# Second set of X input buffers in the dense stage, with loads issued two steps ahead

A Trainium2 kernel in raw Bass, reviewed for correctness before it was run.

## The reference

~~~python
import numpy as np
import jax
import jax.numpy as jnp
def _softmax(x, axis=-1):
    return jax.nn.softmax(x, axis=axis)
def _gelu(x):
    return jax.nn.gelu(x, approximate=True)
def _silu(x):
    return jax.nn.silu(x)
def _sigmoid(x):
    return jax.nn.sigmoid(x)
def _layernorm(x, axis=-1, eps=1e-05):
    m = jnp.mean(x, axis=axis, keepdims=True)
    v = jnp.var(x, axis=axis, keepdims=True)
    return (x - m) / jnp.sqrt(v + eps)
def _scatter_add(tgt, idx, src, axis=0):
    return tgt.at[idx].add(src)
def _segment_sum(src, seg, n):
    return jax.ops.segment_sum(src, seg, n)
kernel_name = 'mk_gnn_resnorm_d4_gnn_r64_f66bf6'
def setup_inputs(seed: int=0):
    np.random.seed(seed)
    _w = jnp.asarray
    def _rec_inputs():
        import jax
        import jax.numpy as jnp
        _gk = jax.random.key(seed)
        x = 0.0007147 + 1 * jax.random.normal(jax.random.fold_in(_gk, 1), (100000, 64), jnp.float32)
        src = jax.random.randint(jax.random.fold_in(_gk, 2), (25000,), 0, 100000, jnp.int32)
        dst = jax.random.randint(jax.random.fold_in(_gk, 3), (25000,), 0, 100000, jnp.int32)
        _o = jnp.argsort(dst, stable=True)
        src = src[_o]
        dst = dst[_o]
        edge_attr_3 = 0.00117183 + 1.0004 * jax.random.normal(jax.random.fold_in(_gk, 12), (25000, 3), jnp.float32)
        return (x, src, dst, edge_attr_3)
    x, src, dst, edge_attr_3 = _rec_inputs()
    def _L0_gnn_setup():
        import jax, jax.numpy as jnp
        import numpy as np
        M = 50000
        E = 12500
        C_IN = 64
        C_OUT = 64
        DIM = 3
        RADIUS = 1.0
        EPS = 1e-05
        def layer_norm(x, g, b):
            mu = jnp.mean(x, axis=-1, keepdims=True)
            var = jnp.mean((x - mu) ** 2, axis=-1, keepdims=True)
            return (x - mu) * jax.lax.rsqrt(var + EPS) * g + b
        key = jax.random.key(seed)
        ks = jax.random.split(key, 12)
        inv = 1.0 / np.sqrt(C_OUT)
        return {'source': jax.random.randint(ks[0], (E,), 0, M), 'target': jax.random.randint(ks[1], (E,), 0, M), 'features': jax.random.normal(ks[2], (M, C_IN), dtype=jnp.float32), 'hood_coords': jax.random.normal(ks[3], (E, DIM), dtype=jnp.float32), 'Wd1': jax.random.normal(ks[4], (DIM, C_OUT), dtype=jnp.float32) / np.sqrt(DIM), 'bd1': jnp.zeros((C_OUT,), jnp.float32), 'g1': jnp.ones((C_OUT,), jnp.float32), 'b1': jnp.zeros((C_OUT,), jnp.float32), 'Wd2': jax.random.normal(ks[5], (C_OUT, C_OUT), dtype=jnp.float32) * inv, 'bd2': jnp.zeros((C_OUT,), jnp.float32), 'g2': jnp.ones((C_OUT,), jnp.float32), 'b2': jnp.zeros((C_OUT,), jnp.float32), 'W1': jax.random.normal(ks[6], (C_IN, C_OUT), dtype=jnp.float32) / np.sqrt(C_IN), 'W2': jax.random.normal(ks[7], (C_IN, C_OUT), dtype=jnp.float32) / np.sqrt(C_IN), 'W3': jax.random.normal(ks[8], (C_IN, C_OUT), dtype=jnp.float32) / np.sqrt(C_IN)}
    _L0_gnn_all = _L0_gnn_setup()
    _L0_gnn_in = {k: v for k, v in _L0_gnn_all.items() if k in ('Wd1', 'bd1', 'g1', 'b1', 'Wd2', 'bd2', 'g2', 'b2', 'W1', 'W2', 'W3')}
    del _L0_gnn_all
    def _L1_gnn_setup():
        import jax, jax.numpy as jnp
        import numpy as np
        N_NODES = 100000
        N_EDGES = 15625
        D = 64
        BN_EPS = 1e-05
        L2_EPS = 1e-12
        key = jax.random.key(seed)
        ks = jax.random.split(key, 7)
        scale = 1.0 / np.sqrt(D)
        x = jax.random.normal(ks[0], (N_NODES, D), dtype=jnp.float32)
        edge_index = jax.random.randint(ks[1], (2, N_EDGES), 0, N_NODES, dtype=jnp.int64)
        W_l = jax.random.normal(ks[2], (D, D), dtype=jnp.float32) * scale
        W_r = jax.random.normal(ks[3], (D, D), dtype=jnp.float32) * scale
        b = jnp.zeros((D,), dtype=jnp.float32)
        gamma = jnp.ones((D,), dtype=jnp.float32)
        beta = jnp.zeros((D,), dtype=jnp.float32)
        return {'x': x, 'W_l': W_l, 'W_r': W_r, 'b': b, 'gamma': gamma, 'beta': beta, 'edge_index': edge_index}
    _L1_gnn_all = _L1_gnn_setup()
    _L1_gnn_in = {k: v for k, v in _L1_gnn_all.items() if k in ('W_l', 'W_r', 'b', 'gamma', 'beta')}
    del _L1_gnn_all
    def _L2_gnn_setup():
        import jax, jax.numpy as jnp
        import numpy as np
        N_NODES = 100000
        N_EDGES = 25000
        INPUT_DIM = 64
        H_DIM = 1
        key = jax.random.key(seed)
        k_h, k_src, k_dst, k_w, k_b = jax.random.split(key, 5)
        h = jax.random.normal(k_h, (N_NODES, INPUT_DIM), dtype=jnp.float32)
        src = jax.random.randint(k_src, (N_EDGES,), 0, N_NODES, dtype=jnp.int32)
        dst = jax.random.randint(k_dst, (N_EDGES,), 0, N_NODES, dtype=jnp.int32)
        W = jax.random.normal(k_w, (H_DIM, 2 * INPUT_DIM), dtype=jnp.float32) * 0.1
        b = jax.random.normal(k_b, (H_DIM,), dtype=jnp.float32) * 0.1
        return {'h': h, 'src': src, 'dst': dst, 'W': W, 'b': b}
    _L2_gnn_all = _L2_gnn_setup()
    _L2_gnn_in = {k: v for k, v in _L2_gnn_all.items() if k in ('W', 'b')}
    del _L2_gnn_all
    def _L3_gnn_setup():
        import jax, jax.numpy as jnp
        import numpy as np
        N_NODES = 100000
        N_EDGES = 25000
        N_FEATS = 64
        HID1 = 128
        HID2 = 128
        def _gcn_conv(x, src, dst, norm, W, b, n_nodes):
            h = x @ W.T
            msg = h[src] * norm[:, None]
            out = jax.ops.segment_sum(msg, dst, num_segments=n_nodes)
            return out + b
        key = jax.random.key(seed)
        ks = jax.random.split(key, 8)
        x = jax.random.normal(ks[0], (N_NODES, N_FEATS), dtype=jnp.float32)
        edge_index = jax.random.randint(ks[1], (2, N_EDGES), 0, N_NODES, dtype=jnp.int64)
        W1 = jax.random.normal(ks[2], (HID1, N_FEATS), dtype=jnp.float32) * (1.0 / np.sqrt(N_FEATS))
        b1 = jnp.zeros((HID1,), dtype=jnp.float32)
        W2 = jax.random.normal(ks[3], (HID2, HID1), dtype=jnp.float32) * (1.0 / np.sqrt(HID1))
        b2 = jnp.zeros((HID2,), dtype=jnp.float32)
        W3 = jax.random.normal(ks[4], (N_FEATS, HID2), dtype=jnp.float32) * (1.0 / np.sqrt(HID2))
        b3 = jnp.zeros((N_FEATS,), dtype=jnp.float32)
        return {'x': x, 'edge_index': edge_index, 'W1': W1, 'b1': b1, 'W2': W2, 'b2': b2, 'W3': W3, 'b3': b3}
    _L3_gnn_all = _L3_gnn_setup()
    _L3_gnn_in = {k: v for k, v in _L3_gnn_all.items() if k in ('W1', 'b1', 'W2', 'b2', 'W3', 'b3')}
    del _L3_gnn_all
    return {'x': x, 'src': src, 'dst': dst, 'edge_attr_3': edge_attr_3, 'L0_gnn_Wd1': _L0_gnn_in['Wd1'], 'L0_gnn_bd1': _L0_gnn_in['bd1'], 'L0_gnn_g1': _L0_gnn_in['g1'], 'L0_gnn_b1': _L0_gnn_in['b1'], 'L0_gnn_Wd2': _L0_gnn_in['Wd2'], 'L0_gnn_bd2': _L0_gnn_in['bd2'], 'L0_gnn_g2': _L0_gnn_in['g2'], 'L0_gnn_b2': _L0_gnn_in['b2'], 'L0_gnn_W1': _L0_gnn_in['W1'], 'L0_gnn_W2': _L0_gnn_in['W2'], 'L0_gnn_W3': _L0_gnn_in['W3'], 'L1_gnn_W_l': _L1_gnn_in['W_l'], 'L1_gnn_W_r': _L1_gnn_in['W_r'], 'L1_gnn_b': _L1_gnn_in['b'], 'L1_gnn_gamma': _L1_gnn_in['gamma'], 'L1_gnn_beta': _L1_gnn_in['beta'], 'L2_gnn_W': _L2_gnn_in['W'], 'L2_gnn_b': _L2_gnn_in['b'], 'L3_gnn_W1': _L3_gnn_in['W1'], 'L3_gnn_b1': _L3_gnn_in['b1'], 'L3_gnn_W2': _L3_gnn_in['W2'], 'L3_gnn_b2': _L3_gnn_in['b2'], 'L3_gnn_W3': _L3_gnn_in['W3'], 'L3_gnn_b3': _L3_gnn_in['b3']}
def reference(x, src, dst, edge_attr_3, L0_gnn_Wd1, L0_gnn_bd1, L0_gnn_g1, L0_gnn_b1, L0_gnn_Wd2, L0_gnn_bd2, L0_gnn_g2, L0_gnn_b2, L0_gnn_W1, L0_gnn_W2, L0_gnn_W3, L1_gnn_W_l, L1_gnn_W_r, L1_gnn_b, L1_gnn_gamma, L1_gnn_beta, L2_gnn_W, L2_gnn_b, L3_gnn_W1, L3_gnn_b1, L3_gnn_W2, L3_gnn_b2, L3_gnn_W3, L3_gnn_b3):
    import jax
    import jax.numpy as jnp
    def _L0_gnn_ref(source, target, features, hood_coords, Wd1, bd1, g1, b1, Wd2, bd2, g2, b2, W1, W2, W3):
        import jax, jax.numpy as jnp
        import numpy as np
        M = 50000
        E = 12500
        C_IN = 64
        C_OUT = 64
        DIM = 3
        RADIUS = 1.0
        EPS = 1e-05
        def layer_norm(x, g, b):
            mu = jnp.mean(x, axis=-1, keepdims=True)
            var = jnp.mean((x - mu) ** 2, axis=-1, keepdims=True)
            return (x - mu) * jax.lax.rsqrt(var + EPS) * g + b
        m = features.shape[0]
        x = hood_coords / RADIUS
        d = jax.nn.gelu(layer_norm(x @ Wd1 + bd1, g1, b1), approximate=False)
        d = jax.nn.gelu(layer_norm(d @ Wd2 + bd2, g2, b2), approximate=False)
        w1 = features @ W1
        w2 = features @ W2
        w3 = features @ W3
        logits = w1[target] - w2[source] + d
        seg_max = jax.ops.segment_max(logits, target, num_segments=m)
        seg_max = jnp.where(jnp.isfinite(seg_max), seg_max, 0.0)
        e = jnp.exp(logits - seg_max[target])
        denom = jax.ops.segment_sum(e, target, num_segments=m)
        a = e / denom[target]
        out = jax.ops.segment_sum(a * (w3[source] + d), target, num_segments=m)
        return out
    def _L1_gnn_ref(x, W_l, W_r, b, gamma, beta, edge_index):
        import jax, jax.numpy as jnp
        import numpy as np
        N_NODES = 100000
        N_EDGES = 15625
        D = 64
        BN_EPS = 1e-05
        L2_EPS = 1e-12
        src, dst = (edge_index[0], edge_index[1])
        n = x.shape[0]
        msgs = x[src]
        summed = jax.ops.segment_sum(msgs, dst, num_segments=n)
        deg = jax.ops.segment_sum(jnp.ones_like(src, dtype=x.dtype), dst, num_segments=n)
        agg = summed / jnp.maximum(deg, 1.0)[:, None]
        h = agg @ W_l + x @ W_r + b
        mu = jnp.mean(h, axis=0)
        var = jnp.mean(jnp.square(h - mu), axis=0)
        h = (h - mu) * jax.lax.rsqrt(var + BN_EPS) * gamma + beta
        h = jax.nn.relu(h)
        norm = jnp.maximum(jnp.sqrt(jnp.sum(jnp.square(h), axis=-1, keepdims=True)), L2_EPS)
        return h / norm
    def _L2_gnn_ref(h, src, dst, W, b):
        import jax, jax.numpy as jnp
        import numpy as np
        N_NODES = 100000
        N_EDGES = 25000
        INPUT_DIM = 64
        H_DIM = 1
        n = h.shape[0]
        x = jnp.concatenate([h[src], h[dst]], axis=-1)
        e = jax.nn.leaky_relu(x @ W.T + b)
        e_max = jax.ops.segment_max(e, dst, num_segments=n)
        e_exp = jnp.exp(e - e_max[dst])
        e_sum = jax.ops.segment_sum(e_exp, dst, num_segments=n)
        alpha = e_exp / e_sum[dst]
        out = jax.ops.segment_sum(h[src] * alpha, dst, num_segments=n)
        return out
    def _L3_gnn_ref(x, edge_index, W1, b1, W2, b2, W3, b3):
        import jax, jax.numpy as jnp
        import numpy as np
        N_NODES = 100000
        N_EDGES = 25000
        N_FEATS = 64
        HID1 = 128
        HID2 = 128
        def _gcn_conv(x, src, dst, norm, W, b, n_nodes):
            h = x @ W.T
            msg = h[src] * norm[:, None]
            out = jax.ops.segment_sum(msg, dst, num_segments=n_nodes)
            return out + b
        n = x.shape[0]
        loop = jnp.arange(n, dtype=edge_index.dtype)
        src = jnp.concatenate([edge_index[0], loop])
        dst = jnp.concatenate([edge_index[1], loop])
        deg = jax.ops.segment_sum(jnp.ones(dst.shape, dtype=x.dtype), dst, num_segments=n)
        dinv = jnp.where(deg > 0, jax.lax.rsqrt(deg), 0.0)
        norm = dinv[src] * dinv[dst]
        h = jax.nn.relu(_gcn_conv(x, src, dst, norm, W1, b1, n))
        h = jax.nn.relu(_gcn_conv(h, src, dst, norm, W2, b2, n))
        h = _gcn_conv(h, src, dst, norm, W3, b3, n)
        return jax.nn.softmax(h, axis=1)
    edge_index = jnp.stack([src, dst])
    x = _layernorm(x + _L0_gnn_ref(src, dst, x, edge_attr_3, L0_gnn_Wd1, L0_gnn_bd1, L0_gnn_g1, L0_gnn_b1, L0_gnn_Wd2, L0_gnn_bd2, L0_gnn_g2, L0_gnn_b2, L0_gnn_W1, L0_gnn_W2, L0_gnn_W3), axis=-1)
    x = _layernorm(x + _L1_gnn_ref(x, L1_gnn_W_l, L1_gnn_W_r, L1_gnn_b, L1_gnn_gamma, L1_gnn_beta, edge_index), axis=-1)
    x = _layernorm(x + _L2_gnn_ref(x, src, dst, L2_gnn_W, L2_gnn_b), axis=-1)
    x = _layernorm(x + _L3_gnn_ref(x, edge_index, L3_gnn_W1, L3_gnn_b1, L3_gnn_W2, L3_gnn_b2, L3_gnn_W3, L3_gnn_b3), axis=-1)
    return x
_drawn_inputs = setup_inputs
def setup_inputs(seed=0):
    import zlib
    import numpy as np
    out = dict(_drawn_inputs(seed))
    spreads = {'L0_gnn_bd1': (0.0, 0.1),
     'L0_gnn_g1': (1.0, 0.2),
     'L0_gnn_b1': (0.0, 0.447),
     'L0_gnn_bd2': (0.0, 0.296),
     'L0_gnn_g2': (1.0, 0.2),
     'L0_gnn_b2': (0.0, 0.458),
     'L1_gnn_b': (0.0, 2.0),
     'L1_gnn_gamma': (1.0, 0.592),
     'L1_gnn_beta': (0.0, 0.54),
     'L3_gnn_b1': (0.0, 0.8),
     'L3_gnn_b2': (0.0, 2.0),
     'L3_gnn_b3': (0.0, 2.0)}
    factors = {'L0_gnn_W1': 64.0, 'L3_gnn_W1': 8.0, 'L3_gnn_W2': 8.0, 'L3_gnn_W3': 6.828}
    for name, (base, spread) in spreads.items():
        noise = np.random.default_rng([zlib.crc32(name.encode()), seed]).standard_normal(out[name].shape)
        drawn = base * np.exp(spread * noise) if base else spread * noise
        out[name] = jnp.asarray(drawn.astype(out[name].dtype))
    for name, factor in factors.items():
        out[name] = (out[name] * factor).astype(out[name].dtype)
    return out
~~~

## The kernel before

This version passed the check below.

Parts that the change does not touch are left out, as marked.

~~~python
import math
import concourse.bass as bass
from concourse import mybir
from contextlib import ExitStack
F32 = mybir.dt.float32
I32 = mybir.dt.int32
BF16 = mybir.dt.bfloat16
ALU = mybir.AluOpType
ACT = mybir.ActivationFunctionType
AX = mybir.AxisListType.X
N = 100000
E = 25000
C = 64
H = 128
P = 128
CT = 4
CE = CT * P
ITERS = -(-E // (2 * CE))
EP = ITERS * 2 * CE
NT = EP // P
ST = 10
NODE_ROWS = 8
DN = P * NODE_ROWS
D_FULL = N // DN
D_REST = (N - D_FULL * DN) // NODE_ROWS
D_ITERS = D_FULL // 2
NONE = 1 << 20
EPS = 1e-5
BIG = 1e30
LN_EXP = "natural_log_exp_and_others"
class Plan:
    def __init__(self, nc, ctx):
        self.nc, self.ctx = nc, ctx
    def sb(self, name, shape, dt=F32):
        return self.ctx.enter_context(self.nc.sbuf_tensor(name, shape, dt))
    def dram(self, name, shape, dt=F32):
        return self.nc.dram_tensor(name, shape, dt, kind="Internal").ap()
class Stage:
# ... lines 39 to 44 left out
    def sb(self, name, shape, dt=F32):
        return self.ctx.enter_context(self.nc.sbuf_tensor(f"{self.name}_{name}", shape, dt))
    def ps(self, name, shape, dt=F32):
        return self.ctx.enter_context(self.nc.psum_tensor(f"{self.name}_{name}", shape, dt))
    def sem(self, name):
        s = self.nc.alloc_semaphore(f"{self.name}_{name}")
# ... lines 51 to 128 left out
def index_stage(nc, k, a):
    Q = NT // 2
# ... lines 131 to 242 left out
def mlp_and_gram_stage(nc, k, a):
    with Stage(nc, "mg") as g:
# ... lines 245 to 264 left out
        X = [g.sb(f"x{b}", [P, NODE_ROWS * C]) for b in range(2)]
        Y = [g.sb(f"y{b}", [P, NODE_ROWS * C]) for b in range(2)]
        Q = [g.sb(f"sq{b}", [P, NODE_ROWS * C]) for b in range(2)]
# ... lines 268 to 273 left out
        with nc.Block() as block:
# ... lines 275 to 316 left out
            def _(sp):
# ... lines 318 to 330 left out
                def load(j, b, parts, used=True):
                    if used:
                        sp.wait_ge(d["cen"], last_of(j - 1, b))
                    sp.dma_start(X[b][0:parts, :], node_rows(a["x"], 2 * j + b, parts)).then_inc(x_in[b], 16)
                def store(j, b, parts):
                    sp.wait_ge(d["norm"], last_of(j, b))
                    sp.dma_start(node_rows(k.x1, 2 * j + b, parts), Y[b][0:parts, :]).then_inc(x1_out[b], 16)
                load(0, 0, P, used=False)
                load(0, 1, P, used=False)
# ... lines 340 to 354 left out
            def _(pe):
# ... lines 356 to 386 left out
                with pe.Fori(0, ITERS) as j:
                    for b in range(2):
                        turn(j, b, 2)
                def gram(j, b, parts, first=False, last=False):
                    pe.wait_ge(d["norm"], last_of(j, b))
                    for n in range(NODE_ROWS):
# ... lines 393 to 459 left out
            def _(dve):
# ... lines 461 to 494 left out
                def norm(j, sizes):
                    for b in range(2):
                        dve.wait_ge(x_in[b], 16 * j + 16)
                        v.tensor_reduce(out=st[b][0:sizes[b], 0, :], in_=groups(X[b][0:sizes[b], :], NODE_ROWS),
                                        op=ALU.add, axis=AX).then_inc(d["sum"], 1)
# ... lines 500 to 522 left out
                v.tensor_copy(k.gram[0:C, P:P + 1], pG[:, C:C + 1])
def node_rows(ap, chunk, parts):
    v = ap[bass.ds(chunk * DN, parts * NODE_ROWS)]
    return v.rearrange("(p n) f -> p (n f)", n=NODE_ROWS)
def attention_stage(nc, k, a):
    with Stage(nc, "at") as g:
        pairs = lambda name, shape, dt=F32: [g.sb(f"{name}{b}", shape, dt) for b in range(2)]
        idx = pairs("idx", [P, 2 * CT], I32)
        G = pairs("G", [P, 2 * CT * C])
        W = pairs("W", [P, 2 * CT * C])
        V = pairs("V", [P, CE])
        XF = pairs("XF", [P, CE])
        anew = pairs("anew", [P, CE])
        L = pairs("L", [P, CE])
        M = pairs("M", [P, CE + 1])
        A = pairs("A", [P, CE])
        S = pairs("S", [P, CE])
        Y = pairs("Y", [P, 2 * CT * C])
        Q = pairs("Q", [P, 2 * CT * C])
        Z = pairs("Z", [P, CT * C])
        R = pairs("R", [P, CT * C])
# ... lines 544 to 557 left out
        with nc.Block() as block:
# ... lines 559 to 582 left out
            def _(sp):
                def load(j, used=True):
# ... lines 585 to 589 left out
                    for b in range(2):
                        sp.wait_ge(got[b], 32 * CT * j + 32 * CT)
                        if used:
                            sp.wait_ge(e["added"], last_of(j - 1, b))
                        sp.dma_start(W[b][:, :], G[b][:, :]).then_inc(copied[b], 16)
                def store(j):
                    for b in range(2):
                        sp.wait_ge(e["norm"], last_of(j, b))
# ... lines 598 to 683 left out
            def _(dve):
# ... lines 685 to 689 left out
                with dve.Fori(0, ITERS) as j:
# ... lines 691 to 752 left out
                    for b in range(2):
                        dve.wait_ge(e["ratio"], last_of(j, b))
                        v.tensor_tensor(groups(Z[b][:, :], CT), groups(Z[b][:, :], CT),
                                        W[b][:, :].rearrange("p (t w c) -> p t w c", t=CT, w=2)[:, :, 1, :],
                                        ALU.add).then_inc(e["added"], 1)
                    for b in range(2):
                        dve.wait_ge(e["added"], last_of(j, b))
                        v.tensor_reduce(out=zt[b][:, 0, :], in_=groups(Z[b][:, :], CT), op=ALU.add, axis=AX)\
                            .then_inc(e["zsum"], 1)
# ... lines 762 to 792 left out
def mean_stage(nc, k):
    with Stage(nc, "me") as g:
# ... lines 795 to 797 left out
        W = pairs("W", [P, CE])
        S = pairs("S", [P, CE])
        X = pairs("X", [P, CE])
        XM = pairs("XM", [P, CE])
# ... lines 802 to 810 left out
        with nc.Block() as block:
# ... lines 812 to 815 left out
            def _(sp):
# ... lines 817 to 827 left out
                def take(j, used=True):
                    for b in range(2):
# ... lines 830 to 832 left out
                        sp.dma_start(ends(W[b])[:, :, 0, :], groups(landing[b][:, :], CT)).then_inc(copied[b], 16)
                def store(j):
                    for b in range(2):
                        sp.wait_ge(e["mean"], last_of(j, b))
# ... lines 837 to 984 left out
def update_stage(nc, k):
    Q2 = NT // 2
    with Stage(nc, "up") as g:
        pairs = lambda name, shape, dt=F32: [g.sb(f"{name}{b}", shape, dt) for b in range(2)]
        X = pairs("X", [P, CE])
        R = pairs("R", [P, CT * C])
        XF = pairs("XF", [P, CE])
        RF = pairs("RF", [P, CE // 2])
        U = pairs("U", [P, 2 * CT * C])
        Q = pairs("Q", [P, 2 * CT * C])
        T = pairs("T", [P, CT * C])
# ... lines 996 to 1007 left out
        with nc.Block() as block:
            @block.sync
            def _(sp):
                def load(j, used=True):
                    for b in range(2):
                        if used:
                            sp.wait_ge(e["added"], last_of(j - 1, b))
                        i = 2 * j + b
                        sp.dma_start(ends(X[b])[:, :, 0, :], one(by_chunk(k.d1), i)).then_inc(x_in[b], 16)
                        sp.dma_start(ends(X[b])[:, :, 1, :], one(by_chunk(k.agg), i)).then_inc(x_in[b], 16)
                        sp.dma_start(groups(R[b][:, :], CT), one(by_chunk(k.s1), i)).then_inc(x_in[b], 16)
                def store(j):
                    for b in range(2):
                        sp.wait_ge(e["norm"], last_of(j, b))
# ... lines 1022 to 1036 left out
            def _(pe):
                t = nc.tensor
                with pe.Fori(0, ITERS) as j:
                    for b in range(2):
                        pe.wait_ge(x_in[b], 48 * j + 48)
                        pe.wait_ge(e["flat"], 2 * j)
                        for n in range(CT):
                            t.transpose(pX[b][:, n * P:n * P + P], X[b][:, n * P:n * P + P], k.ident[:, :])
                        for n in range(CT // 2):
                            i = t.transpose(pR[b][:, n * P:n * P + P], R[b][:, n * P:n * P + P], k.ident[:, :])
# ... lines 1047 to 1060 left out
                for n, src in enumerate((dot, k.dinv)):
                    for h in range(2):
                        i = t.transpose(pX[n][0:Q2, h * P:h * P + P],
                                        src[:, :].rearrange("p (q h) -> p h q", h=2)[:, h, :], k.ident[:, :])
                i.then_inc(e["tail_pe"], 1)
# ... lines 1066 to 1073 left out
            def _(act):
                s = nc.scalar
                s.preload_act_table_set(LN_EXP)
                with act.Fori(0, ITERS) as j:
                    for b in range(2):
                        act.wait_ge(e["turned"], last_of(j, b))
                        act.wait_ge(e["product"], 2 * j)
                        s.activation(XF[b][:, :], pX[b][:, :], ACT.Copy)
                        s.activation(RF[b][:, :], pR[b][:, :], ACT.Copy).then_inc(e["flat"], 1)
                    for b in range(2):
# ... lines 1084 to 1108 left out
            def _(dve):
                v = nc.vector
                U8 = lambda b: groups(U[b][:, :], 2 * CT)
                with dve.Fori(0, ITERS) as j:
# ... lines 1113 to 1122 left out
                    for b in range(2):
                        dve.wait_ge(e["scaled"], last_of(j, b))
                        v.tensor_tensor(U8(b)[:, 0:CT, :], U8(b)[:, 0:CT, :], ends(X[b])[:, :, 0, :], ALU.add)
                        v.tensor_tensor(U8(b)[:, CT:2 * CT, :], U8(b)[:, CT:2 * CT, :], groups(R[b][:, :], CT), ALU.add)\
                            .then_inc(e["added"], 1)
                    for b in range(2):
                        dve.wait_ge(e["added"], last_of(j, b))
                        v.tensor_reduce(out=st[b][:, 2, :], in_=U8(b), op=ALU.add, axis=AX).then_inc(e["sum"], 1)
                    for b in range(2):
# ... lines 1132 to 1155 left out
                dve.wait_ge(e["tail_pe"], 1)
                v.tensor_copy(dvq[:, :], pX[1][0:Q2, 0:2 * P]).then_inc(e["tail"], 1)
                v.tensor_tensor(dq[:, :], pX[0][0:Q2, 0:2 * P], k.lastq[:, :], ALU.mult).then_inc(e["tail"], 1)
                dve.wait_ge(e["tail"], 3)
                v.tensor_tensor_scan(left(cum[:, :]), left(more[:, :]), left(zero[:, :]), 1.0, ALU.mult, ALU.add)\
# ... lines 1161 to 1177 left out
def attention2_stage(nc, k):
    with Stage(nc, "a2") as g:
# ... lines 1180 to 1182 left out
        W = pairs("W", [P, CE])
        D = pairs("D", [P, CT * C])
        AD = pairs("AD", [P, CE])
        XF = pairs("XF", [P, CE])
        anew = pairs("anew", [P, CE])
        L = pairs("L", [P, CE])
        M = pairs("M", [P, CE + 1])
        A = pairs("A", [P, CE])
        S = pairs("S", [P, CE])
        Y = pairs("Y", [P, 2 * CT * C])
        Q = pairs("Q", [P, 2 * CT * C])
        T = pairs("T", [P, CT * C])
# ... lines 1195 to 1199 left out
        e = {n: g.sem(n) for n in ("staged", "passed", "starts", "turned", "ends", "own", "anew", "product", "sum1",
                                   "logits", "maxed", "shifted", "diffs", "weights", "weighed", "summed", "back",
                                   "recip", "ratio", "added", "sum", "cen", "sq", "sumsq", "ln", "dev", "norm", "over")}
        sems = dict(staged=e["staged"], passed=e["passed"], landed=landed, got=got, copied=copied)
        high = slice(C, P)
        with nc.Block() as block:
# ... lines 1206 to 1209 left out
            def _(sp):
                def load(j, used=True):
# ... lines 1212 to 1216 left out
                    for b in range(2):
                        i = 2 * j + b
                        if used:
                            sp.wait_ge(e["added"], last_of(j - 1, b))
                        sp.dma_start(groups(D[b][:, :], CT), one(by_chunk(k.d2), i)).then_inc(own_in[b], 16)
                        sp.dma_start(AD[b][:, :], row(k.att_d[bass.ds(i * CE, CE)], CE).to_broadcast([P, CE]))\
                            .then_inc(own_in[b], 16)
                    for b in range(2):
# ... lines 1225 to 1228 left out
                        sp.dma_start(ends(W[b])[:, :, 1, :], groups(landing[b][:, :], CT)).then_inc(copied[b], 16)
                def store(j):
                    for b in range(2):
                        i = 2 * j + b
# ... lines 1233 to 1241 left out
                with sp.Fori(0, ITERS - 1) as j:
                    load(j + 1)
                    store(j)
                store(ITERS - 1)
                for b in range(2):
                    sp.wait_ge(rows_out[b], 48 * ITERS)
# ... lines 1248 to 1300 left out
            def _(dve):
# ... lines 1302 to 1308 left out
                with dve.Fori(0, ITERS) as j:
# ... lines 1310 to 1348 left out
                    for b in range(2):
                        dve.wait_ge(e["ratio"], last_of(j, b))
                        v.tensor_tensor(Y8(b)[:, 0:CT, :], Y8(b)[:, 0:CT, :], groups(D[b][:, :], CT), ALU.add)\
                            .then_inc(e["added"], 1)
                    for b in range(2):
                        dve.wait_ge(e["added"], last_of(j, b))
                        dve.wait_ge(e["own"], last_of(j, b))
                        v.tensor_reduce(out=st[b][:, 0, :], in_=Y8(b), op=ALU.add, axis=AX).then_inc(e["sum"], 1)
# ... lines 1357 to 1372 left out
def gcn1_stage(nc, k):
    with Stage(nc, "g1") as g:
# ... lines 1375 to 1377 left out
        W = pairs("W", [P, CE])
        SF = pairs("SF", [C, CE])
        T = pairs("T", [P, CE])
        HS = pairs("HS", [P, CT * H])
        HD = pairs("HD", [P, CT * H])
# ... lines 1383 to 1391 left out
        with nc.Block() as block:
# ... lines 1393 to 1396 left out
            def _(sp):
                def load(j, used=True):
# ... lines 1399 to 1407 left out
                    for b in range(2):
                        sp.wait_ge(got[b], 16 * CT * j + 16 * CT)
                        sp.dma_start(ends(W[b])[:, :, 0, :], groups(landing[b][:, :], CT)).then_inc(copied[b], 16)
                def store(j):
                    for b in range(2):
                        sp.wait_ge(e["relu_s"], last_of(j, b))
# ... lines 1414 to 1418 left out
                with sp.Fori(0, ITERS - 1) as j:
                    load(j + 1)
                    store(j)
                store(ITERS - 1)
                for b in range(2):
                    sp.wait_ge(rows_out[b], 32 * ITERS)
# ... lines 1425 to 1492 left out
def gcn2_stage(nc, k):
    with Stage(nc, "g2") as g:
# ... lines 1495 to 1497 left out
        W = pairs("W", [P, CT * H])
        D = pairs("D", [P, CT * H])
        DR = pairs("DR", [P, CE])
        WF = pairs("WF", [P, CE])
        DF = pairs("DF", [P, CE])
        S = pairs("S", [P, CE])
        HS = pairs("HS", [P, CE])
        HD = pairs("HD", [P, CE])
        Z = pairs("Z", [P, 2 * CT * C])
# ... lines 1507 to 1515 left out
        with nc.Block() as block:
# ... lines 1517 to 1520 left out
            def _(sp):
                def load(j, used=True):
# ... lines 1523 to 1535 left out
                    for b in range(2):
# ... lines 1537 to 1539 left out
                        sp.dma_start(W[b][:, :], landing[b][:, :]).then_inc(copied[b], 16)
                def store(j):
                    for b in range(2):
                        i = 2 * j + b
# ... lines 1544 to 1548 left out
                with sp.Fori(0, ITERS - 1) as j:
                    load(j + 1)
                    store(j)
                store(ITERS - 1)
                for b in range(2):
                    sp.wait_ge(rows_out[b], 32 * ITERS)
# ... lines 1555 to 1634 left out
def output_stage(nc, k, out):
    with Stage(nc, "ou") as g:
# ... lines 1637 to 1640 left out
        W = pairs("W", [P, CE])
        T = pairs("T", [P, CE])
        X3 = pairs("X3", [P, CT * C])
        O = pairs("O", [P, CT * C])
        Q = pairs("Q", [P, CT * C])
        F = pairs("F", [P, CT * C])
# ... lines 1647 to 1652 left out
        e = {n: g.sem(n) for n in ("staged", "passed", "starts", "turned", "flat", "summed", "totals", "scaled", "biased",
                                   "max", "less", "exp", "esum", "erec", "soft", "added", "sum", "cen", "sq", "sumsq",
                                   "ln", "dev", "norm", "put")}
        gp = nc.gpsimd
        with nc.Block() as block:
            @block.gpsimd
            def _(pool):
                in_tables, in_out = pool.to_reg(EP - 1), pool.to_reg(N - 1)
                def gather(j):
                    for b in range(2):
                        if not isinstance(j, int):
                            pool.wait_ge(copied[b], 16 * j)
                        gp.tensor_copy(idx[b][:, :], k.pos[:, bass.ds((2 * j + b) * CT, CT)])\
# ... lines 1666 to 1694 left out
            def _(sp):
                def load(j, used=True):
# ... lines 1697 to 1701 left out
                    for b in range(2):
# ... lines 1703 to 1706 left out
                        if used:
                            sp.wait_ge(e["added"], last_of(j - 1, b))
                        sp.dma_start(groups(X3[b][:, :], CT), one(by_chunk(k.x3), i)).then_inc(own_in[b], 16)
                    for b in range(2):
# ... lines 1711 to 1758 left out
            def _(dve):
# ... lines 1760 to 1765 left out
                with dve.Fori(0, ITERS) as j:
# ... lines 1767 to 1786 left out
                        v.tensor_tensor(O4(b), O4(b), over(st[b][:, 0, :], C), ALU.subtract).then_inc(e["less"], 1)
                    for b in range(2):
                        dve.wait_ge(e["exp"], last_of(j, b))
                        v.tensor_reduce(out=st[b][:, 1, :], in_=O4(b), op=ALU.add, axis=AX).then_inc(e["esum"], 1)
                    for b in range(2):
                        dve.wait_ge(e["esum"], last_of(j, b))
                        v.reciprocal(st[b][:, 0, :], st[b][:, 1, :]).then_inc(e["erec"], 1)
                    for b in range(2):
                        dve.wait_ge(e["erec"], last_of(j, b))
                        v.tensor_tensor(O4(b), O4(b), over(st[b][:, 0, :], C), ALU.mult).then_inc(e["soft"], 1)
                    for b in range(2):
                        dve.wait_ge(e["soft"], last_of(j, b))
                        v.tensor_tensor(O4(b), O4(b), groups(X3[b][:, :], CT), ALU.add).then_inc(e["added"], 1)
                    for b in range(2):
                        dve.wait_ge(e["added"], last_of(j, b))
                        v.tensor_reduce(out=st[b][:, 1, :], in_=O4(b), op=ALU.add, axis=AX).then_inc(e["sum"], 1)
                    for b in range(2):
                        dve.wait_ge(e["sum"], last_of(j, b))
                        v.scalar_tensor_tensor(O4(b), over(st[b][:, 1, :], C), -1.0 / C, O4(b), ALU.mult, ALU.add)\
                            .then_inc(e["cen"], 1)
                    for b in range(2):
                        dve.wait_ge(e["sq"], last_of(j, b))
                        v.tensor_reduce(out=st[b][:, 2, :], in_=groups(Q[b][:, :], CT), op=ALU.add, axis=AX)\
                            .then_inc(e["sumsq"], 1)
                    for b in range(2):
                        dve.wait_ge(e["dev"], last_of(j, b))
                        dve.wait_ge(scattered[b], 16 * CT * j)
                        v.tensor_tensor(groups(F[b][:, :], CT), O4(b), over(st[b][:, 3, :], C), ALU.mult)\
                            .then_inc(e["norm"], 1)
def reuse(eng, sem, value):
    if not (isinstance(value, int) and value == 0):
        eng.wait_ge(sem, value)
def dense_stage(nc, k, out):
    with Stage(nc, "de") as g:
        pairs = lambda name, shape, dt=F32: [g.sb(f"{name}{b}", shape, dt) for b in range(2)]
        G, F = NODE_ROWS, NODE_ROWS * C
        X = pairs("X", [P, F])
        XF = pairs("XF", [P, F])
        U = pairs("U", [P, F])
        Q = pairs("Q", [P, F])
        X3 = [pairs(f"X3{w}", [P, F]) for w in range(2)]
        UF = pairs("UF", [P, F])
        H1 = pairs("H1", [P, 2, F])
        H2 = pairs("H2", [P, 2, F])
        ZF = pairs("ZF", [P, F])
        O = pairs("O", [P, F])
        R = pairs("R", [P, F])
        st = pairs("st", [P, 9, G])
        pX = [g.ps(f"pX{b}", [P, F]) for b in range(2)]
        pU = [g.ps(f"pU{b}", [P, F]) for b in range(2)]
        pH = [[g.ps(f"pH{b}{h}", [P, F]) for h in range(2)] for b in range(2)]
        x_in = g.pair("x_in"); o_out = g.pair("o_out")
        e = {n: g.sem(n) for n in (
            "turned", "flat", "product", "relu", "sq", "sumsq", "clamped", "ln", "inv", "scaled", "added", "sum", "cen",
            "sq2", "sumsq2", "ln2", "dev", "norm", "turned3", "flat3", "first0", "first1", "hid0", "hid1", "second0",
            "second1", "deep0", "deep1", "third", "zflat", "back", "max", "less", "exp", "esum", "erec", "soft", "mixed",
            "sq4", "sumsq4", "ln4", "dev4", "norm4")}
        last = D_FULL // 2
        assert D_FULL % 2 == 1 and last % 2 == 0
        def sizes(q):
            return (P, D_REST) if isinstance(q, int) and q == last else (P, P)
        def schedule(eng, step):
            step(0, None, 1)
            with eng.Fori(0, last // 2 - 1) as j:
                step(2 * j + 1, 2 * j, 0)
                step(2 * j + 2, 2 * j + 1, 1)
            step(last - 1, last - 2, 0)
            step(last, last - 1, 1)
            step(None, last, 0)
        with nc.Block() as block:
            @block.sync
            def _(sp):
                def load(q):
                    for b in range(2):
                        reuse(sp, e["added"], 2 * q)
                        p = sizes(q)[b]
                        sp.dma_start(X[b][0:p, :], node_rows(k.x1, 2 * q + b, p)).then_inc(x_in[b], 16)
                def store(q):
                    for b in range(2):
                        p = sizes(q)[b]
                        sp.wait_ge(e["norm4"], last_of(q, b))
                        sp.dma_start(node_rows(out, 2 * q + b, p), O[b][0:p, :]).then_inc(o_out[b], 16)
                load(0)
                load(1)
                with sp.Fori(0, last - 2) as j:
                    load(j + 2)
                    store(j)
                load(last)
                store(last - 2)
                store(last - 1)
                store(last)
                for b in range(2):
                    sp.wait_ge(o_out[b], 16 * (last + 1))
            @block.tensor
            def _(pe):
                t = nc.tensor
                def step(q, r, w):
                    if q is not None:
                        for b, p in enumerate(sizes(q)):
                            pe.wait_ge(x_in[b], 16 * q + 16)
                            reuse(pe, e["flat"], 2 * q)
                            for n in range(G // 2):
                                i = t.transpose(pX[b][:, n * P:n * P + p], X[b][0:p, n * P:n * P + P],
                                                k.ident[0:p, 0:p])
                            i.then_inc(e["turned"], 1)
                    if r is not None:
                        for b, p in enumerate(sizes(r)):
                            pe.wait_ge(e["norm"], last_of(r, b))
                            reuse(pe, e["zflat"], 2 * r)
                            for n in range(G // 2):
                                i = t.transpose(pH[b][0][:, n * P:n * P + p], X3[w][b][0:p, n * P:n * P + P],
                                                k.ident[0:p, 0:p])
                            i.then_inc(e["turned3"], 1)
                    if q is not None:
                        for b, p in enumerate(sizes(q)):
                            pe.wait_ge(e["flat"], last_of(q, b))
                            reuse(pe, e["relu"], 2 * q)
                            t.matmul(pU[b][0:p, :], k.ones[0:1, 0:p], k.shift[:, :, :].rearrange("a n c -> a (n c)"),
                                     start=True, stop=False, skip_group_check=True)
                            for n in range(G // 2):
                                i = t.matmul(pU[b][0:p, n * P:n * P + P], XF[b][:, n * P:n * P + p], k.wbn_r[:, :],
                                             start=False, stop=n == G // 2 - 1, skip_group_check=True)
                            i.then_inc(e["product"], 1)
                    if r is not None:
                        for b in range(2):
                            pe.wait_ge(e["flat3"], last_of(r, b))
                            reuse(pe, e["less"], 2 * r)
                            for h in range(2):
                                rows = slice(h * C, h * C + C)
                                t.matmul(pH[b][h][:, :], k.w1[rows, :], UF[b][rows, :], start=True, stop=True)\
                                    .then_inc(e[f"first{h}"], 1)
                        for b in range(2):
                            for h in range(2):
                                pe.wait_ge(e[f"hid{h}"], last_of(r, b))
                                t.matmul(pH[b][h][:, :], k.w2[:, :], H1[b][:, h, :], start=True, stop=True)\
                                    .then_inc(e[f"second{h}"], 1)
                        for b in range(2):
                            for h in range(2):
                                pe.wait_ge(e[f"deep{h}"], last_of(r, b))
# ... lines 1926 to 1936 left out
            def _(act):
                s = nc.scalar
                s.preload_act_table_set(LN_EXP)
                def hidden(r, h):
                    for b in range(2):
                        act.wait_ge(e[f"first{h}"], last_of(r, b))
                        reuse(act, e[f"second{h}"], 2 * r)
                        s.activation(H1[b][:, h, :], pH[b][h][:, :], ACT.Relu, bias=k.col[:, 4:5])\
                            .then_inc(e[f"hid{h}"], 1)
                def deeper(r, h):
                    for b in range(2):
                        act.wait_ge(e[f"second{h}"], last_of(r, b))
                        reuse(act, e["third"], 2 * r)
                        s.activation(H2[b][:, h, :], pH[b][h][:, :], ACT.Relu, bias=k.col[:, 5:6])\
                            .then_inc(e[f"deep{h}"], 1)
                def step(q, r, w):
                    first = [] if q is None else [(b, slice(0, p)) for b, p in enumerate(sizes(q))]
                    second = [] if r is None else [(b, slice(0, p)) for b, p in enumerate(sizes(r))]
                    for b, p in first:
                        act.wait_ge(e["turned"], last_of(q, b))
                        reuse(act, e["product"], 2 * q)
                        s.activation(XF[b][:, :], pX[b][:, :], ACT.Copy).then_inc(e["flat"], 1)
                    for b, p in second:
                        act.wait_ge(e["turned3"], last_of(r, b))
                        reuse(act, e["first1"], 2 * r)
                        s.activation(UF[b][:, :], pH[b][0][:, :], ACT.Copy).then_inc(e["flat3"], 1)
                    for b, p in first:
                        act.wait_ge(e["product"], last_of(q, b))
                        reuse(act, e["norm"], 2 * q)
                        s.activation(U[b][p, :], pU[b][p, :], ACT.Relu).then_inc(e["relu"], 1)
                    for b, p in first:
                        act.wait_ge(e["relu"], last_of(q, b))
                        reuse(act, e["sumsq2"], 2 * q)
                        s.activation(Q[b][p, :], U[b][p, :], ACT.Square).then_inc(e["sq"], 1)
                    if r is not None:
                        hidden(r, 0)
                    for b, p in first:
                        act.wait_ge(e["clamped"], last_of(q, b))
                        s.activation(st[b][p, 1, :], st[b][p, 0, :], ACT.Ln, scale=2.0 ** 20).then_inc(e["ln"], 1)
                    for b, p in first:
                        act.wait_ge(e["ln"], last_of(q, b))
                        s.activation(st[b][p, 1, :], st[b][p, 1, :], ACT.Exp, scale=-0.5, bias=k.eps[p, 2:3])\
                            .then_inc(e["inv"], 1)
                    if r is not None:
                        hidden(r, 1)
                        deeper(r, 0)
                        deeper(r, 1)
                    for b, p in first:
                        act.wait_ge(e["cen"], last_of(q, b))
                        s.activation(Q[b][p, :], U[b][p, :], ACT.Square).then_inc(e["sq2"], 1)
                    for b, p in second:
                        act.wait_ge(e["third"], last_of(r, b))
                        reuse(act, e["back"], 2 * r)
                        s.activation(ZF[b][:, :], pH[b][0][:, :], ACT.Identity, bias=k.col[:, 6:7])\
                            .then_inc(e["zflat"], 1)
                    for b, p in first:
                        act.wait_ge(e["sumsq2"], last_of(q, b))
                        s.activation(st[b][p, 3, :], st[b][p, 3, :], ACT.Ln, scale=(1.0 + EPS) / C,
                                     bias=k.eps[p, 1:2]).then_inc(e["ln2"], 1)
                    for b, p in first:
                        act.wait_ge(e["ln2"], last_of(q, b))
                        s.activation(st[b][p, 4, :], st[b][p, 3, :], ACT.Exp, scale=-0.5).then_inc(e["dev"], 1)
                    for b, p in second:
                        act.wait_ge(e["less"], last_of(r, b))
                        s.activation(O[b][p, :], O[b][p, :], ACT.Exp).then_inc(e["exp"], 1)
                    for b, p in second:
                        act.wait_ge(e["mixed"], last_of(r, b))
                        s.activation(R[b][p, :], O[b][p, :], ACT.Square).then_inc(e["sq4"], 1)
                    for b, p in second:
                        act.wait_ge(e["sumsq4"], last_of(r, b))
                        s.activation(st[b][p, 7, :], st[b][p, 7, :], ACT.Ln, scale=1.0 / C, bias=k.eps[p, 0:1])\
                            .then_inc(e["ln4"], 1)
                    for b, p in second:
                        act.wait_ge(e["ln4"], last_of(r, b))
                        s.activation(st[b][p, 8, :], st[b][p, 7, :], ACT.Exp, scale=-0.5).then_inc(e["dev4"], 1)
                schedule(act, step)
            @block.gpsimd
            def _(pool):
                gp = nc.gpsimd
                def step(q, r, w):
                    if q is not None:
                        for b, p in enumerate(sizes(q)):
                            pool.wait_ge(e["scaled"], last_of(q, b))
                            gp.tensor_tensor(U[b][0:p, :], U[b][0:p, :], X[b][0:p, :], ALU.add)\
                                .then_inc(e["added"], 1)
                    if r is not None:
                        for b, p in enumerate(sizes(r)):
                            pool.wait_ge(e["erec"], last_of(r, b))
                            O8 = groups(O[b][0:p, :], G)
                            gp.tensor_tensor(O8, O8, over(st[b][0:p, 5, :], C), ALU.mult).then_inc(e["soft"], 1)
                schedule(pool, step)
            @block.vector
            def _(dve):
                v = nc.vector
                def step(q, r, w):
                    first = [] if q is None else [(b, slice(0, p)) for b, p in enumerate(sizes(q))]
                    second = [] if r is None else [(b, slice(0, p)) for b, p in enumerate(sizes(r))]
                    g8 = lambda t, b, p: groups(t[b][p, :], G)
                    for b, p in first:
                        dve.wait_ge(e["sq"], last_of(q, b))
                        v.tensor_reduce(out=st[b][p, 0, :], in_=g8(Q, b, p), op=ALU.add, axis=AX).then_inc(e["sumsq"], 1)
                    for b, p in first:
                        dve.wait_ge(e["sumsq"], last_of(q, b))
                        v.tensor_scalar(st[b][p, 0, :], st[b][p, 0, :], 1e-24, None, ALU.max)\
                            .then_inc(e["clamped"], 1)
                    for b, p in first:
                        dve.wait_ge(e["inv"], last_of(q, b))
                        v.tensor_tensor(g8(U, b, p), g8(U, b, p), over(st[b][p, 1, :], C), ALU.mult)\
                            .then_inc(e["scaled"], 1)
                    for b, p in first:
                        dve.wait_ge(e["added"], last_of(q, b))
                        v.tensor_reduce(out=st[b][p, 2, :], in_=g8(U, b, p), op=ALU.add, axis=AX).then_inc(e["sum"], 1)
                    for b, p in first:
                        dve.wait_ge(e["sum"], last_of(q, b))
                        v.scalar_tensor_tensor(g8(U, b, p), over(st[b][p, 2, :], C), -1.0 / C, g8(U, b, p),
                                               ALU.mult, ALU.add).then_inc(e["cen"], 1)
                    for b, p in first:
                        dve.wait_ge(e["sq2"], last_of(q, b))
                        v.tensor_reduce(out=st[b][p, 3, :], in_=g8(Q, b, p), op=ALU.add, axis=AX)\
                            .then_inc(e["sumsq2"], 1)
# ... lines 2057 to 2064 left out
                    for b, p in second:
                        dve.wait_ge(e["max"], last_of(r, b))
                        reuse(dve, o_out[b], 16 * r)
                        v.tensor_tensor(g8(O, b, p), groups(pH[b][1][p, :], G), over(st[b][p, 5, :], C),
                                        ALU.subtract).then_inc(e["less"], 1)
# ... lines 2070 to 2088 left out
_RAW = ["x", "edge_attr_3"] + ["L0_gnn_" + n for n in "Wd1 bd1 g1 b1 Wd2 bd2 g2 b2 W1 W2 W3".split()] + \
    ["L1_gnn_" + n for n in "W_l W_r b gamma beta".split()] + ["L2_gnn_W", "L2_gnn_b"] + \
    ["L3_gnn_b1", "L3_gnn_b2", "L3_gnn_b3"]
def kernel(**inputs):
# ... lines 2093 to 2106 left out
    for n, v in arrays.items():
        arrays[n] = v = np.ascontiguousarray(v)
        aps[n] = nc.dram_tensor("in_" + n, v.shape, mybir.dt.from_np(v.dtype), kind="ExternalInput").ap()
    out = nc.dram_tensor("out", (N, C), F32, kind="ExternalOutput").ap()
# ... lines 2111 to 2114 left out
~~~

## The change

The dense stage held one X buffer per half `b`, so a load for step q could start only after step q-1 had finished its residual add. The change gives X two generations, `X[w][b]`, chosen by the parity of q. The sync engine then waits only for the adds of step q-2, which lets the next input arrive while the current step computes. The sync loop is unrolled by two so that the buffer index stays static, and PE and GpSimd select the same buffer through `X[1 - w]`.

~~~diff
--- before.py
+++ after.py
@@ -1819,9 +1819,9 @@
 def dense_stage(nc, k, out):
     with Stage(nc, "de") as g:
         pairs = lambda name, shape, dt=F32: [g.sb(f"{name}{b}", shape, dt) for b in range(2)]
         G, F = NODE_ROWS, NODE_ROWS * C
-        X = pairs("X", [P, F])
+        X = [pairs(f"X{w}", [P, F]) for w in range(2)]
         XF = pairs("XF", [P, F])
         U = pairs("U", [P, F])
         Q = pairs("Q", [P, F])
         X3 = [pairs(f"X3{w}", [P, F]) for w in range(2)]
@@ -1855,27 +1855,29 @@
             step(None, last, 0)
         with nc.Block() as block:
             @block.sync
             def _(sp):
-                def load(q):
-                    for b in range(2):
-                        reuse(sp, e["added"], 2 * q)
+                def load(q, w):
+                    for b in range(2):
+                        if not isinstance(q, int) or q >= 2:
+                            sp.wait_ge(e["added"], 2 * q - 2)
                         p = sizes(q)[b]
-                        sp.dma_start(X[b][0:p, :], node_rows(k.x1, 2 * q + b, p)).then_inc(x_in[b], 16)
+                        sp.dma_start(X[w][b][0:p, :], node_rows(k.x1, 2 * q + b, p)).then_inc(x_in[b], 16)
                 def store(q):
                     for b in range(2):
                         p = sizes(q)[b]
                         sp.wait_ge(e["norm4"], last_of(q, b))
                         sp.dma_start(node_rows(out, 2 * q + b, p), O[b][0:p, :]).then_inc(o_out[b], 16)
-                load(0)
-                load(1)
-                with sp.Fori(0, last - 2) as j:
-                    load(j + 2)
-                    store(j)
-                load(last)
-                store(last - 2)
-                store(last - 1)
-                store(last)
+                load(0, 0)
+                load(1, 1)
+                with sp.Fori(0, last // 2 - 1) as j:
+                    load(2 * j + 2, 0)
+                    store(2 * j)
+                    load(2 * j + 3, 1)
+                    store(2 * j + 1)
+                load(last, 0)
+                for q in range(last - 2, last + 1):
+                    store(q)
                 for b in range(2):
                     sp.wait_ge(o_out[b], 16 * (last + 1))
             @block.tensor
             def _(pe):
@@ -1885,9 +1887,9 @@
                         for b, p in enumerate(sizes(q)):
                             pe.wait_ge(x_in[b], 16 * q + 16)
                             reuse(pe, e["flat"], 2 * q)
                             for n in range(G // 2):
-                                i = t.transpose(pX[b][:, n * P:n * P + p], X[b][0:p, n * P:n * P + P],
+                                i = t.transpose(pX[b][:, n * P:n * P + p], X[1 - w][b][0:p, n * P:n * P + P],
                                                 k.ident[0:p, 0:p])
                             i.then_inc(e["turned"], 1)
                     if r is not None:
                         for b, p in enumerate(sizes(r)):
@@ -2016,9 +2018,9 @@
                 def step(q, r, w):
                     if q is not None:
                         for b, p in enumerate(sizes(q)):
                             pool.wait_ge(e["scaled"], last_of(q, b))
-                            gp.tensor_tensor(U[b][0:p, :], U[b][0:p, :], X[b][0:p, :], ALU.add)\
+                            gp.tensor_tensor(U[b][0:p, :], U[b][0:p, :], X[1 - w][b][0:p, :], ALU.add)\
                                 .then_inc(e["added"], 1)
                     if r is not None:
                         for b, p in enumerate(sizes(r)):
                             pool.wait_ge(e["erec"], last_of(r, b))
~~~

## The check

The check is the build for the chip, then a run in the instruction-level simulator with its race detector on. The run must end, and the outputs must be finite and agree with the reference within bounds. The ways it can end:

A. it passes
B. a data race: two accesses to the same memory (SBUF, PSUM or DRAM) that nothing orders, a PSUM bank conflict among them
C. a semaphore race: a wait that different increments can meet, or an increment or clear that is not ordered with a wait and can change what the wait sees
D. deadlock or hang: instructions wait on each other for ever, whether the build finds the cycle, the simulator stops, or the run times out
E. NaN or inf turns up in an output or on the way
F. wrong values: finite, but they differ from the reference by more than the check allows
G. a read of memory that was never written or still holds another tile's data, or an access out of bounds
H. the build refuses the kernel: no space, an operand or instruction that the hardware rules do not allow, or a check of the builder such as low-precision accumulation
I. the chip stops the program with an error

## The review, before the run

Sizes: `D_FULL` = 97, `D_REST` = 84 and `last` = 48, so q runs 0..48. Only q = 48, b = 1 is short.

**Buffer choice.** `schedule` gives w = 1 for even q and w = 0 for odd q. `X[1 - w]` is therefore X[0] for even q and X[1] for odd q. The loads are `load(0, 0)`, `load(1, 1)`, `load(2 * j + 2, 0)`, `load(2 * j + 3, 1)` and `load(last, 0)`. Parity agrees everywhere, including 48 in X[0].

**Trips.** `sp.Fori(0, last // 2 - 1)` runs j = 0..22. It loads 2..47 and stores 0..45. The tail loads 48 and stores 46, 47 and 48. Each q is loaded and stored once, and `o_out` ends at 16 * 49 as awaited.

**Reuse of X.** load(q) overwrites the data of q-2. `e["added"]` rises by 2 per step, so it stands at 2(q-2)+2 = 2q-2 once both adds of q-2 are done. This equals `sp.wait_ge(e["added"], 2 * q - 2)`. The PE transposes of q-2 are ordered too, through turned, flat, product, relu, sq, sumsq, clamped, ln, inv, scaled and added. Write-after-read is closed.

**Deadlock.** Before `store(2 * j)`, SP has already issued the loads for 2j+1 and 2j+2. norm4 of 2j needs only step (2j+1, 2j). `load(2 * j + 3, 1)` needs added >= 4j+4, which that same step supplies. `load(last, 0)` needs 94, met by q = 46. There is no cycle.

**Space, names and shapes.** The change adds two tensors of 2 KiB per partition. Visible dense-stage SBUF is then about 60 KiB plus the persistent tables. Names X00..X11 do not collide with X300..X311 or XF0/XF1. The 84-row slice is used alike by load, transpose and add. PSUM tiles and arithmetic are unchanged.

**Output semaphore.** A later store to `o_out[b]` needs norm4 of its step. That follows `less`, which waits for `o_out[b] >= 16 * r`. Only one store per half is outstanding.

**Input semaphore, the least trusted place.** X now has four buffers, but `x_in = g.pair("x_in")` still supplies two semaphores indexed by b alone. Every load of a half ends in `.then_inc(x_in[b], 16)`. PE waits with `pe.wait_ge(x_in[b], 16 * q + 16)`.

In the old code load(1) waited for added >= 2. That could happen only after PE had consumed load(0), so one DMA per half was in flight and the count named a particular load.

Now `load(0, 0)` and `load(1, 1)` are issued with no wait between them. Two DMAs, into X[0][0] and X[1][0], both add to x_in[0]. PE's first wait is x_in[0] >= 16, while 32 increments may be on their way. Eight from each transfer satisfy it with X[0][0] half landed, and so do all 16 from load(1) alone.

The same holds in steady state. load(q) needs only the adds of q-2, so the load of q-1 may still be outstanding. The count then stands at 16(q-1) plus any mixture of the two.

Issuing both from SP does not repair this. The Trainium skill's page "DMA: Bandwidth & Descriptors" says a DMA's 16 increments come from engines that finish independently. It also says two in-flight DMAs sharing a semaphore can satisfy the earlier one's wait early, and advises one semaphore per in-flight slot.

Other visible input waits in this kernel total a whole group, such as `48 * j + 48` in the update stage, whose next group is held back until the current one is consumed. This change breaks that pattern. A detector that checks which increments can meet a wait should object at PE's x_in wait. If it reasons only about memory, the same hole appears as a DMA write of X against a transpose read. If it treats the SP queue as completing in order, the version passes with correct values.

The repair is an x_in semaphore per (w, b), with each wait counting only that buffer's loads.

Chances: A 0.15, B 0.07, C 0.73, D 0.01, E 0.01, F 0.01, G 0.01, H 0.01, I 0.00.

Forecast: C

## The result

The version failed with a semaphore race.

~~~text
SemaphoreRace: PE (I-2362) waits for semaphore $100 de_x_in0 >= 16, which can be met by SP (I-2234) (incremented it to 16) and also by SP (I-2236) (incremented it to 32): on hardware the wait may pass after either.
~~~

## The repair

A later version passed the same check. Against the failing version:

~~~diff
--- before.py
+++ after.py
@@ -1829,19 +1829,19 @@
         H1 = pairs("H1", [P, 2, F])
         H2 = pairs("H2", [P, 2, F])
         ZF = pairs("ZF", [P, F])
         O = pairs("O", [P, F])
         R = pairs("R", [P, F])
         st = pairs("st", [P, 9, G])
         pX = [g.ps(f"pX{b}", [P, F]) for b in range(2)]
         pU = [g.ps(f"pU{b}", [P, F]) for b in range(2)]
         pH = [[g.ps(f"pH{b}{h}", [P, F]) for h in range(2)] for b in range(2)]
-        x_in = g.pair("x_in"); o_out = g.pair("o_out")
+        x_in = [g.pair(f"x_in{w}_") for w in range(2)]; o_out = g.pair("o_out")
         e = {n: g.sem(n) for n in (
             "turned", "flat", "product", "relu", "sq", "sumsq", "clamped", "ln", "inv", "scaled", "added", "sum", "cen",
             "sq2", "sumsq2", "ln2", "dev", "norm", "turned3", "flat3", "first0", "first1", "hid0", "hid1", "second0",
             "second1", "deep0", "deep1", "third", "zflat", "back", "max", "less", "exp", "esum", "erec", "soft", "mixed",
             "sq4", "sumsq4", "ln4", "dev4", "norm4")}
         last = D_FULL // 2
         assert D_FULL % 2 == 1 and last % 2 == 0
         def sizes(q):
             return (P, D_REST) if isinstance(q, int) and q == last else (P, P)
@@ -1855,19 +1855,19 @@
             step(None, last, 0)
         with nc.Block() as block:
             @block.sync
             def _(sp):
                 def load(q, w):
                     for b in range(2):
                         if not isinstance(q, int) or q >= 2:
                             sp.wait_ge(e["added"], 2 * q - 2)
                         p = sizes(q)[b]
-                        sp.dma_start(X[w][b][0:p, :], node_rows(k.x1, 2 * q + b, p)).then_inc(x_in[b], 16)
+                        sp.dma_start(X[w][b][0:p, :], node_rows(k.x1, 2 * q + b, p)).then_inc(x_in[w][b], 16)
                 def store(q):
                     for b in range(2):
                         p = sizes(q)[b]
                         sp.wait_ge(e["norm4"], last_of(q, b))
                         sp.dma_start(node_rows(out, 2 * q + b, p), O[b][0:p, :]).then_inc(o_out[b], 16)
                 load(0, 0)
                 load(1, 1)
                 with sp.Fori(0, last // 2 - 1) as j:
                     load(2 * j + 2, 0)
@@ -1879,19 +1879,19 @@
                     store(q)
                 for b in range(2):
                     sp.wait_ge(o_out[b], 16 * (last + 1))
             @block.tensor
             def _(pe):
                 t = nc.tensor
                 def step(q, r, w):
                     if q is not None:
                         for b, p in enumerate(sizes(q)):
-                            pe.wait_ge(x_in[b], 16 * q + 16)
+                            pe.wait_ge(x_in[1 - w][b], 8 * q + (16 if w else 8))
                             reuse(pe, e["flat"], 2 * q)
                             for n in range(G // 2):
                                 i = t.transpose(pX[b][:, n * P:n * P + p], X[1 - w][b][0:p, n * P:n * P + P],
                                                 k.ident[0:p, 0:p])
                             i.then_inc(e["turned"], 1)
                     if r is not None:
                         for b, p in enumerate(sizes(r)):
                             pe.wait_ge(e["norm"], last_of(r, b))
                             reuse(pe, e["zflat"], 2 * r)
~~~

## Why

The fault is a mismatch between buffers and semaphores. The change gives X four buffers, `X[w][b]`, but keeps `x_in = g.pair("x_in")`, which is one semaphore for each half b. Loads into both generations of a half end in `.then_inc(x_in[b], 16)`, and PE still waits with `pe.wait_ge(x_in[b], 16 * q + 16)`.

The message can be counted out. `load(0, 0)` and `load(1, 1)` skip their wait, because q is an integer below 2. SP therefore issues four DMAs in a row: q = 0 b = 0, q = 0 b = 1, q = 1 b = 0, q = 1 b = 1. The two with b = 0 take `de_x_in0` to 16 and to 32. They are two apart in issue order, as I-2234 and I-2236 are in the message.

PE's first wait on that semaphore is at q = 0, where 16 * 0 + 16 = 16. Nothing holds I-2236 back until PE has passed this wait, so its increments can help to meet it. The value 16 then does not show that the load of q = 0 is complete.

The version before did not have this freedom. Its load(1) ran `reuse(sp, e["added"], 2 * q)`, a wait for added >= 2. Both adds of q = 0 come after the PE transposes of q = 0, by the chain turned, flat, product, relu, sq, sumsq, clamped, ln, inv, scaled. PE had thus passed its wait before the second load began.

By the code, later trips have the same hole. In `Fori`, load(q) waits only for added >= 2q-2, the adds of step q-2. The store that precedes it from q = 3 on, of step q-3, needs only PE work done before PE's wait for step q-1. Two loads on one semaphore can therefore be in flight on any trip. The tool names only the first pair, so the later trips rest on this count alone.

The repair changes three lines, and all three are needed:

- `x_in = [g.pair(f"x_in{w}_") for w in range(2)]` makes a semaphore for each buffer.
- `.then_inc(x_in[w][b], 16)` counts each load on its own buffer's semaphore.
- `pe.wait_ge(x_in[1 - w][b], 8 * q + (16 if w else 8))` recounts the wait. For even q, w = 1, and q/2 + 1 loads have gone to that semaphore, so 16(q/2 + 1) = 8q + 16. For odd q, w = 0, and (q + 1)/2 loads give 8q + 8. For q = 0, 1, 2, 3 the values are 16, 16, 32, 32.

The next increment of the same semaphore is load(q+2). It waits for added >= 2(q+2) - 2 = 2q + 2, which means both adds of step q, and these follow PE's wait for q. One DMA per semaphore is outstanding at a time, as before the change. This is a cure, since each wait can now be met only by the load it is meant for. The doubled buffers and the loads issued ahead are kept.

The unrolled SP loop, the parity choice `X[1 - w]` and the wait on `added` stay as they were and pass in the repaired version. The looser wait exposed the shared semaphore, but the repair did not need to change it. The runs do not show what values the failing version would have produced.

## On a chip

It could do harm on a chip: the Trainium skill's page "DMA: Bandwidth & Descriptors" says two in-flight DMAs that share a semaphore can meet the earlier one's wait before that one has landed. PE could then transpose an X buffer that is only partly filled, and wrong values would follow with no error. This rests on that page and the code; no chip run is shown.

## The review in hindsight

The review chose C and named the wait that the tool reports. The deciding step was to compare the number of buffers with the number of semaphores after closing the memory hazards: "X now has four buffers, but `x_in = g.pair("x_in")` still supplies two semaphores indexed by b alone." It then found the old wait that had kept the loads apart, and put the count at 32 increments against a wait for 16.

One clause goes too far. Its "and so do all 16 from load(1) alone" treats the two loads as free to finish in any order. The DMA page the review cites says a semaphore increment lands only after every earlier write from the same SDMA engine. With 128-row loads split alike over 16 engines, load(1)'s increment from an engine follows load(0)'s share on that engine. The review's other case, eight increments from each load, remains possible: eight engines have finished both loads and eight have finished neither. It is enough for the race.

The proposed repair, one semaphore per (w, b) with its own count, is the one that passed.

## What to carry to other kernels

When a change adds a buffer generation so that loads may run ahead, count the DMAs that can be in flight on each semaphore, not only the hazards on the buffers. A wait for a running total may not name a particular load when the next increment of that semaphore is not held back until the wait has passed. Check whether the wait that was relaxed was also what kept those increments apart. If it was, one repair is a semaphore for each buffer with the counts recomputed for its share of the steps; then check again what holds back the next increment of each.
